# Length of the PE clock warm-up at the start of a raw-Bass non-local attention kernel

A Trainium2 kernel in raw Bass, reviewed for correctness before it was run.

## The reference

~~~python
import numpy as np
import jax
import jax.numpy as jnp
def _softmax(x, axis=-1):
    return jax.nn.softmax(x, axis=axis)
def _gelu(x):
    return jax.nn.gelu(x, approximate=True)
def _silu(x):
    return jax.nn.silu(x)
def _sigmoid(x):
    return jax.nn.sigmoid(x)
def _layernorm(x, axis=-1, eps=1e-05):
    m = jnp.mean(x, axis=axis, keepdims=True)
    v = jnp.var(x, axis=axis, keepdims=True)
    return (x - m) / jnp.sqrt(v + eps)
def _scatter_add(tgt, idx, src, axis=0):
    return tgt.at[idx].add(src)
def _segment_sum(src, seg, n):
    return jax.ops.segment_sum(src, seg, n)
kernel_name = 'mk_conv_seq_d1_conv_nchw256_r2_31b3e3'
def setup_inputs(seed: int=0):
    np.random.seed(seed)
    _w = jnp.asarray
    def _rec_inputs():
        import jax
        import jax.numpy as jnp
        _gk = jax.random.key(seed)
        x = 7.22e-05 + 1 * jax.random.normal(jax.random.fold_in(_gk, 1), (8, 128, 32, 32), jnp.float32)
        return x
    x = _rec_inputs()
    def _L0_conv_setup():
        import jax, jax.numpy as jnp
        import numpy as np
        BN_EPS = 1e-05
        key = jax.random.key(seed)
        ks = jax.random.split(key, 8)
        B, C, H, W = (8, 128, 32, 32)
        Ci = 64
        s_in = 1.0 / np.sqrt(C)
        s_int = 1.0 / np.sqrt(Ci)
        return {'x': jax.random.normal(ks[0], (B, C, H, W), jnp.float32), 'w_g': jax.random.normal(ks[1], (Ci, C), jnp.float32) * s_in, 'b_g': jnp.zeros((Ci,), jnp.float32), 'w_theta': jax.random.normal(ks[2], (Ci, C), jnp.float32) * s_in, 'b_theta': jnp.zeros((Ci,), jnp.float32), 'w_phi': jax.random.normal(ks[3], (Ci, C), jnp.float32) * s_in, 'b_phi': jnp.zeros((Ci,), jnp.float32), 'w_out': jax.random.normal(ks[4], (C, Ci), jnp.float32) * s_int, 'b_out': jnp.zeros((C,), jnp.float32), 'bn_gamma': jnp.ones((C,), jnp.float32), 'bn_beta': jnp.zeros((C,), jnp.float32), 'bn_mean': jnp.zeros((C,), jnp.float32), 'bn_var': jnp.ones((C,), jnp.float32)}
    _L0_conv_all = _L0_conv_setup()
    _L0_conv_in = {k: v for k, v in _L0_conv_all.items() if k in ('w_g', 'b_g', 'w_theta', 'b_theta', 'w_phi', 'b_phi', 'w_out', 'b_out', 'bn_gamma', 'bn_beta', 'bn_mean', 'bn_var')}
    del _L0_conv_all
    return {'x': x, 'L0_conv_w_g': _L0_conv_in['w_g'], 'L0_conv_b_g': _L0_conv_in['b_g'], 'L0_conv_w_theta': _L0_conv_in['w_theta'], 'L0_conv_b_theta': _L0_conv_in['b_theta'], 'L0_conv_w_phi': _L0_conv_in['w_phi'], 'L0_conv_b_phi': _L0_conv_in['b_phi'], 'L0_conv_w_out': _L0_conv_in['w_out'], 'L0_conv_b_out': _L0_conv_in['b_out'], 'L0_conv_bn_gamma': _L0_conv_in['bn_gamma'], 'L0_conv_bn_beta': _L0_conv_in['bn_beta'], 'L0_conv_bn_mean': _L0_conv_in['bn_mean'], 'L0_conv_bn_var': _L0_conv_in['bn_var']}
def reference(x, L0_conv_w_g, L0_conv_b_g, L0_conv_w_theta, L0_conv_b_theta, L0_conv_w_phi, L0_conv_b_phi, L0_conv_w_out, L0_conv_b_out, L0_conv_bn_gamma, L0_conv_bn_beta, L0_conv_bn_mean, L0_conv_bn_var):
    import jax
    import jax.numpy as jnp
    def _L0_conv_ref(x, w_g, b_g, w_theta, b_theta, w_phi, b_phi, w_out, b_out, bn_gamma, bn_beta, bn_mean, bn_var):
        import jax, jax.numpy as jnp
        import numpy as np
        BN_EPS = 1e-05
        B, C, H, W = x.shape
        Ci = w_g.shape[0]
        N = H * W
        g = (jnp.einsum('bchw,oc->bhwo', x, w_g) + b_g).reshape(B, N, Ci)
        theta = (jnp.einsum('bchw,oc->bhwo', x, w_theta) + b_theta).reshape(B, N, Ci)
        phi = (jnp.einsum('bchw,oc->bohw', x, w_phi) + b_phi[:, None, None]).reshape(B, Ci, N)
        att = jax.nn.softmax(jnp.einsum('bnc,bcm->bnm', theta, phi), axis=-1)
        y = jnp.einsum('bnm,bmc->bnc', att, g).reshape(B, H, W, Ci)
        out = jnp.einsum('bhwc,oc->bohw', y, w_out) + b_out[:, None, None]
        inv = bn_gamma / jnp.sqrt(bn_var + BN_EPS)
        out = out * inv[:, None, None] + (bn_beta - bn_mean * inv)[:, None, None]
        return x + out
    def _gn(v, G=32, eps=1e-05):
        B_, C_, H_, W_ = v.shape
        g = v.reshape(B_, G, C_ // G, H_, W_)
        m = jnp.mean(g, axis=(2, 3, 4), keepdims=True)
        s = jnp.var(g, axis=(2, 3, 4), keepdims=True)
        return ((g - m) / jnp.sqrt(s + eps)).reshape(v.shape)
    def _ln_c(v, eps=1e-06):
        m = jnp.mean(v, axis=1, keepdims=True)
        s = jnp.var(v, axis=1, keepdims=True)
        return (v - m) / jnp.sqrt(s + eps)
    def _ln_t(v, eps=1e-05):
        m = jnp.mean(v, axis=-1, keepdims=True)
        s = jnp.var(v, axis=-1, keepdims=True)
        return (v - m) / jnp.sqrt(s + eps)
    def _to_tokens(v):
        B_, C_, H_, W_ = v.shape
        return v.reshape(B_, C_, H_ * W_).transpose(0, 2, 1)
    def _from_tokens(t, like):
        B_, C_, H_, W_ = like.shape
        return t.transpose(0, 2, 1).reshape(B_, C_, H_, W_)
    x = _L0_conv_ref(x, L0_conv_w_g, L0_conv_b_g, L0_conv_w_theta, L0_conv_b_theta, L0_conv_w_phi, L0_conv_b_phi, L0_conv_w_out, L0_conv_b_out, L0_conv_bn_gamma, L0_conv_bn_beta, L0_conv_bn_mean, L0_conv_bn_var)
    return x
_drawn_inputs = setup_inputs
def setup_inputs(seed=0):
    import zlib
    import numpy as np
    out = dict(_drawn_inputs(seed))
    spreads = {'L0_conv_b_g': (0.0, 0.1),
     'L0_conv_b_theta': (0.0, 0.1),
     'L0_conv_b_phi': (0.0, 0.1),
     'L0_conv_b_out': (0.0, 0.1),
     'L0_conv_bn_gamma': (1.0, 0.2),
     'L0_conv_bn_beta': (0.0, 0.1),
     'L0_conv_bn_mean': (0.0, 0.1),
     'L0_conv_bn_var': (1.0, 0.2)}
    factors = {}
    for name, (base, spread) in spreads.items():
        noise = np.random.default_rng([zlib.crc32(name.encode()), seed]).standard_normal(out[name].shape)
        drawn = base * np.exp(spread * noise) if base else spread * noise
        out[name] = jnp.asarray(drawn.astype(out[name].dtype))
    for name, factor in factors.items():
        out[name] = (out[name] * factor).astype(out[name].dtype)
    return out
~~~

## The kernel before

This version passed the check below.

~~~python
def build_nonlocal_attention(nc, x, w_tp_t, w_g_t, w_out_t, channel_vectors, out):
    from contextlib import ExitStack
    import concourse.bass as bass
    from concourse import mybir
    F32 = mybir.dt.float32
    F32R = mybir.dt.float32r
    F16 = mybir.dt.float16
    ALU = mybir.AluOpType
    ACT = mybir.ActivationFunctionType
    AX = mybir.AxisListType
    B, C, H, W = x.shape
    N = H * W
    CI = w_g_t.shape[1]
    P = 128
    BANK = 512
    EPS = 1e-5
    PROB_SCALE = 2.0 ** 15
    G_TOP = 2.0 ** 14
    G_LEAST = 1e-30
    MT = N // P
    TILES = B * MT
    HALF_TILES = BANK // P
    HALVES = TILES // HALF_TILES
    PER_IMAGE = N // BANK
    STEPS = 2 * MT
    LAG = 4
    FIRST_G_LATER = 3
    STACKS = 6
    PROB_RING = 4
    WARM_UP = 10
    LAST_PIECES = (slice(0, BANK - P), slice(BANK - P, BANK))
    FIRST_ORDER = ((0, 0), (1, 0), (1, 1), (0, 1))
    assert (C, CI, MT, PER_IMAGE, HALF_TILES) == (P, P // 2, 8, 2, 4) and B % 2 == 0
    x_v = x.rearrange("b c h w -> c b (h w)")
    out_v = out.rearrange("b c h w -> c b (h w)")
    with ExitStack() as ctx:
        def sbuf(name, shape, dt):
            return ctx.enter_context(nc.sbuf_tensor(name, shape, dt))
        def psum(name, shape, dt=F32):
            return ctx.enter_context(nc.psum_tensor(name, shape, dt))
        def sem(name):
            return ctx.enter_context(nc.semaphore(name))
        w_tp = sbuf("w_tp", [P, 4 * CI], F32)
        wg = sbuf("wg", [P, CI], F32)
        w_tp_hi = sbuf("w_tp_hi", [P, P], F32R)
        w_tp_lo = sbuf("w_tp_lo", [P, P], F32R)
        wout = sbuf("wout", [P, C + 1], F32)
        vec = sbuf("vec", [P, 8], F32)
        ident = sbuf("ident", [P, P], F32)
        warm = sbuf("warm", [P, P], F32)
        table_probe = sbuf("table_probe", [P, 1], F32)
        bn = sbuf("bn", [P, 8], F32)
        BIAS_TP, BIAS_TT, BIAS_PP, B_OUT, GAMMA, BETA, MEAN, VAR = (vec[:, i:i + 1] for i in range(8))
        VAR_EPS, STD, RSTD, INV, MEAN_INV, BETA_SHIFT, BIAS_SUM, SHIFT = (bn[:, i:i + 1] for i in range(8))
        x_in = [sbuf(f"x_in{i}", [P, N], F32) for i in range(2)]
        x_hi = sbuf("x_hi", [P, N], F32R)
        x_lo = sbuf("x_lo", [P, N], F32R)
        qk = sbuf("qk", [P, N], F32)
        hi = sbuf("hi", [P, N], F32R)
        lo = sbuf("lo", [P, N], F32R)
        theta_hl = [sbuf(f"theta_hl{i}", [P, N], F32R) for i in range(2)]
        phi_hh = [sbuf(f"phi_hh{i}", [P, N], F32R) for i in range(2)]
        phi_ll = [sbuf(f"phi_ll{i}", [P, N], F32R) for i in range(2)]
        g_channels = sbuf("g_channels", [P, BANK], F32)
        g_raw = sbuf("g_raw", [P, MT, CI], F32)
        g_scaled = sbuf("g_scaled", [P, MT, CI], F32)
        g_parts = [sbuf(f"g_parts{i}", [P, MT, 2 * CI], F16) for i in range(2)]
        g_peak = sbuf("g_peak", [P, 2], F32)
        g_peak_all = sbuf("g_peak_all", [P, 2], F32)
        g_unit = sbuf("g_unit", [P, 2], F32)
        g_factor = sbuf("g_factor", [P, 2], F32)
        y_unit = sbuf("y_unit", [P, 2], F32)
        resid = [sbuf(f"resid{i}", [P, N], F32) for i in range(2)]
        probs = [sbuf(f"probs{i}", [P, N], F32) for i in range(PROB_RING)]
        neg_max = sbuf("neg_max", [P, STEPS], F32)
        row_sum = sbuf("row_sum", [P, STEPS], F32)
        inv_sum = sbuf("inv_sum", [P, STEPS], F32)
        pt_hi = [sbuf(f"pt_hi{i}", [P, MT, BANK], F16) for i in range(2)]
        pt_lo = [sbuf(f"pt_lo{i}", [P, MT, BANK], F16) for i in range(2)]
        y_norm = sbuf("y_norm", [P, BANK], F32)
        ps_scores = [psum(f"ps_scores{i}", [P, N]) for i in range(2)]
        ps_flip = [psum(f"ps_flip{i}", [P, BANK]) for i in range(2)]
        ps_y = psum("ps_y", [P, BANK])
        ps_misc = psum("ps_misc", [P, BANK])
        w_tp_in = sem("w_tp_in")
        w_g_in = sem("w_g_in")
        w_out_in = sem("w_out_in")
        vectors_in = sem("vectors_in")
        x_arrived = [[sem(f"x_arrived{i}{c}") for c in range(PER_IMAGE)] for i in range(2)]
        stacked = [sem(f"stacked{i}") for i in range(2)]
        stored = [sem(f"stored{i}") for i in range(2)]
        ident_zero = sem("ident_zero")
        ident_ready = sem("ident_ready")
        warm_ready = sem("warm_ready")
        bn_step = sem("bn_step")
        bn_std = sem("bn_std")
        g_bias_ready = sem("g_bias_ready")
        shift_ready = sem("shift_ready")
        first_proj = sem("first_proj")
        first_hi = sem("first_hi")
        first_lo = sem("first_lo")
        w_hi_ready = sem("w_hi_ready")
        w_lo_ready = sem("w_lo_ready")
        x_hi_ready = sem("x_hi_ready")
        x_lo_ready = sem("x_lo_ready")
        proj_ready = sem("proj_ready")
        proj_out = sem("proj_out")
        hi_ready = sem("hi_ready")
        lo_ready = sem("lo_ready")
        g_ready = sem("g_ready")
        g_channels_out = sem("g_channels_out")
        g_flipped = sem("g_flipped")
        g_out = sem("g_out")
        g_peak_ready = sem("g_peak_ready")
        g_peak_everywhere = sem("g_peak_everywhere")
        g_unit_ready = sem("g_unit_ready")
        g_factor_ready = sem("g_factor_ready")
        g_hi_ready = sem("g_hi_ready")
        g_scaled_ready = sem("g_scaled_ready")
        g_split = sem("g_split")
        resid_ready = sem("resid_ready")
        scores_ready = sem("scores_ready")
        max_ready = sem("max_ready")
        probs_ready = sem("probs_ready")
        flipped = sem("flipped")
        pt_hi_ready = sem("pt_hi_ready")
        pt_lo_ready = sem("pt_lo_ready")
        y_ready = sem("y_ready")
        inv_sum_ready = sem("inv_sum_ready")
        probs_scaled = sem("probs_scaled")
        y_unit_ready = sem("y_unit_ready")
        y_scaled = sem("y_scaled")
        conv_ready = sem("conv_ready")
        result_ready = sem("result_ready")
        block = ctx.enter_context(nc.Block())
        def tile_at(it, k):
            return it * STEPS + k
        def half_at(it, k):
            return it * (STEPS // HALF_TILES) + k // HALF_TILES
        def image_at(it, k):
            return it * (STEPS // MT) + k // MT
        def exists(index, count):
            return not isinstance(index, int) or 0 <= index < count
        def wait(eng, semaphore, value):
            if not isinstance(value, int) or value > 0:
                eng.wait_ge(semaphore, value)
        def tile_is(it, k, t):
            return isinstance(it, int) and tile_at(it, k) == t
        def is_first(image):
            return isinstance(image, int) and image == 0
        def g_step(image, j):
            return j + FIRST_G_LATER if is_first(image) else j
        def run_steps(eng, step, head=MT):
            turns = (TILES - head - MT) // STEPS
            for k in range(head):
                step(0, k)
            with eng.Fori(0, turns) as it:
                for k in range(head, head + STEPS):
                    step(it, k)
            for k in range(head, TILES - turns * STEPS + LAG):
                step(turns, k)
        @block.sync
        def _(sp):
            def load_x(b, r):
                for c in range(PER_IMAGE):
                    cols = slice(c * BANK, (c + 1) * BANK)
                    src = x_v[:, b, cols] if isinstance(b, int) else x_v[:, bass.ds(b, 1), cols]
                    sp.dma_start(x_in[r][:, cols], src).then_inc(x_arrived[r][c], 16)
            load_x(0, 0)
            sp.dma_start(wg[:, :], w_g_t).then_inc(w_g_in, 16)
            sp.dma_start(wout[0:CI, :], w_out_t).then_inc(w_out_in, 16)
            sp.dma_start(wout[CI:P, :], w_out_t).then_inc(w_out_in, 16)
            load_x(1, 1)
            def store(it, k):
                h = half_at(it, k)
                if not exists(h, HALVES):
                    return
                part = (k // HALF_TILES) % PER_IMAGE
                ring = (k // MT) % 2
                sp.wait_ge(result_ready, h + 1)
                cols = slice(part * BANK, (part + 1) * BANK)
                dst = out_v[:, image_at(it, k), cols] if isinstance(h, int) else \
                    out_v[:, bass.ds(image_at(it, k), 1), cols]
                sp.dma_start(dst, resid[ring][:, cols]).then_inc(stored[ring], 16)
            def restack(target, to, source, start, r):
                sp.dma_start(target[to:to + CI, :].bitcast(F32),
                             source[start:start + CI, :].bitcast(F32)).then_inc(stacked[r], 16)
            def image(it, k):
                b, r = image_at(it, k), (k // MT) % 2
                store(it, k - 2 * MT + HALF_TILES)
                if exists(b + 2, B):
                    sp.wait_ge(g_ready, b + 1)
                    sp.wait_ge(resid_ready, b + 1)
                    load_x(b + 2, r)
                if exists(b + 1, B):
                    sp.wait_ge(hi_ready, b + 1)
                    restack(theta_hl[1 - r], 0, hi, 0, 1 - r)
                    restack(phi_hh[1 - r], 0, hi, CI, 1 - r)
                    restack(phi_hh[1 - r], CI, hi, CI, 1 - r)
                store(it, k - MT)
                if exists(b + 1, B):
                    sp.wait_ge(lo_ready, 2 * b + 2)
                    restack(theta_hl[1 - r], CI, lo, 0, 1 - r)
                    restack(phi_ll[1 - r], 0, lo, CI, 1 - r)
                    restack(phi_ll[1 - r], CI, lo, CI, 1 - r)
            image(0, 0)
            image(0, MT)
            with sp.Fori(1, B // 2 - 1) as it:
                image(it, 0)
                image(it, MT)
            image(B // 2 - 1, 0)
            image(B // 2 - 1, MT)
            store(B // 2, -2 * MT + HALF_TILES)
            store(B // 2, -MT)
            for n, piece in enumerate(LAST_PIECES):
                sp.wait_ge(result_ready, HALVES + n)
                cols = slice(N - BANK + piece.start, N - BANK + piece.stop)
                sp.dma_start(out_v[:, B - 1, cols], resid[1][:, cols]).then_inc(stored[1], 16)
            sp.wait_ge(stored[0], 16 * HALVES // 2)
            sp.wait_ge(stored[1], 16 * (HALVES // 2 + 1))
        @block.gpsimd
        def _(pool):
            nc.gpsimd.memset(ident[:, :], 0.0).then_inc(ident_zero, 1)
            pool.wait_ge(ident_zero, 1)
            nc.gpsimd.affine_select(out=ident[:, :], in_=ident[:, :], compare_op=ALU.not_equal, fill=1.0,
                                    base=0, pattern=[[-1, P]], channel_multiplier=1).then_inc(ident_ready, 1)
            level = pool.alloc_register("level")
            def hold(semaphore, value):
                if not isinstance(value, int):
                    pool.reg_mov(level, value)
                    pool.wait_ge(ident_ready, 1)
                    pool.wait_ge(semaphore, level)
                elif value > 0:
                    pool.wait_ge(semaphore, value)
            def step(it, k):
                b, j, r = image_at(it, k), k % MT, k // MT % 2
                t = tile_at(it, k - 1)
                if exists(t, TILES):
                    p = probs[(k - 1) % PROB_RING]
                    at = (k - 1) % STEPS
                    hold(inv_sum_ready, t + 1)
                    nc.gpsimd.tensor_scalar(out=p[:, :], in0=p[:, :], scalar1=inv_sum[:, at:at + 1],
                                            scalar2=1.0, op0=ALU.mult, op1=ALU.mult).then_inc(probs_scaled, 1)
                if tile_is(it, k, 1):
                    spread_peak(0, 0)
                if j == g_step(b, 0) and exists(b, B):
                    hold(g_factor_ready, b + 1)
                    nc.gpsimd.tensor_scalar(out=g_parts[r][:, :, 0:CI], in0=g_raw[:, :, :],
                                            scalar1=g_factor[:, r:r + 1], scalar2=1.0,
                                            op0=ALU.mult, op1=ALU.mult).then_inc(g_hi_ready, 1)
                    nc.gpsimd.tensor_scalar(out=g_scaled[:, :, :], in0=g_raw[:, :, :],
                                            scalar1=g_factor[:, r:r + 1], scalar2=1.0,
                                            op0=ALU.mult, op1=ALU.mult).then_inc(g_scaled_ready, 1)
                if j == g_step(b, 1) and exists(b, B):
                    hold(g_hi_ready, b + 1)
                    hold(g_scaled_ready, b + 1)
                    nc.gpsimd.tensor_tensor(g_parts[r][:, :, CI:2 * CI], g_scaled[:, :, :],
                                            g_parts[r][:, :, 0:CI], ALU.subtract).then_inc(g_split, 1)
                if j == 2 and exists(b + 1, B):
                    hold(proj_out, 2 * b + 2)
                    if exists(b - 1, B) or not isinstance(b, int):
                        hold(stacked[r], it * 16 * STACKS + 16 * STACKS * ((k // MT + 1) // 2))
                    nc.gpsimd.tensor_scalar(out=hi[:, :], in0=qk[:, :], scalar1=1.0, scalar2=0.0,
                                            op0=ALU.mult, op1=ALU.add).then_inc(hi_ready, 1)
                if j in (3, 4) and exists(b + 1, B):
                    cols = slice((j - 3) * BANK, (j - 2) * BANK)
                    hold(hi_ready, b + 1)
                    nc.gpsimd.tensor_tensor(lo[:, cols], qk[:, cols], hi[:, cols].bitcast(F32),
                                            ALU.subtract).then_inc(lo_ready, 1)
                if j == 5 and exists(b + 2, B):
                    hold(g_ready, b + 2)
                    split_x(it * 16 + 16 * (k // STEPS + 2), r, 0)
                if j in (6, 7) and exists(b + 2, B):
                    split_x(b + 2, r, j - 5)
                if j == 1 and exists(b, B):
                    hold(shift_ready, 1)
                    for c in range(PER_IMAGE):
                        hold(x_arrived[r][c], it * 16 + 16 * (k // STEPS + 1))
                    hold(stored[r], it * 16 * PER_IMAGE + 16 * PER_IMAGE * (k // STEPS))
                    nc.gpsimd.tensor_scalar(out=resid[r][:, :], in0=x_in[r][:, :], scalar1=SHIFT, scalar2=1.0,
                                            op0=ALU.add, op1=ALU.mult).then_inc(resid_ready, 1)
                if j == 7 and exists(b + 1, B):
                    spread_peak(b + 1, 1 - r)
            def split_x(count, r, part):
                if part == 0:
                    for c in range(PER_IMAGE):
                        hold(x_arrived[r][c], count)
                    nc.gpsimd.tensor_scalar(out=x_hi[:, :], in0=x_in[r][:, :], scalar1=1.0, scalar2=0.0,
                                            op0=ALU.mult, op1=ALU.add).then_inc(x_hi_ready, 1)
                else:
                    cols = slice((part - 1) * BANK, part * BANK)
                    hold(x_hi_ready, count)
                    nc.gpsimd.tensor_tensor(x_lo[:, cols], x_in[r][:, cols], x_hi[:, cols].bitcast(F32),
                                            ALU.subtract).then_inc(x_lo_ready, 1)
            def spread_peak(b, r):
                hold(g_peak_ready, b + 1)
                nc.gpsimd.partition_all_reduce(g_peak_all[:, r:r + 1], g_peak[:, r:r + 1], P,
                                               bass.bass_isa.ReduceOp.max).then_inc(g_peak_everywhere, 1)
            theta_phi = w_tp[:, CI:3 * CI]
            pool.wait_ge(w_tp_in, 16)
            nc.gpsimd.tensor_scalar(out=w_tp_hi[:, :], in0=theta_phi, scalar1=1.0, scalar2=0.0,
                                    op0=ALU.mult, op1=ALU.add).then_inc(w_hi_ready, 1)
            pool.wait_ge(w_hi_ready, 1)
            nc.gpsimd.tensor_tensor(w_tp_lo[:, :], theta_phi, w_tp_hi[:, :].bitcast(F32),
                                    ALU.subtract).then_inc(w_lo_ready, 1)
            split_x(16, 1, 0)
            split_x(1, 1, 1)
            split_x(1, 1, 2)
            run_steps(pool, step, head=STEPS)
        @block.scalar
        def _(act):
            def evacuate_g(b, source, target):
                wait(act, g_split, b)
                nc.scalar.activation(target, source, ACT.Copy).then_inc(g_out, 1)
            def scale_y(h, r, source, cols):
                act.wait_ge(y_ready, h + 1)
                nc.scalar.activation(y_norm[:, cols], source, ACT.Copy,
                                     scale=y_unit[:, r:r + 1]).then_inc(y_scaled, 1)
            act.dma_start(w_tp[:, :], w_tp_t).then_inc(w_tp_in, 16)
            act.dma_start(vec[:, :], channel_vectors).then_inc(vectors_in, 16)
            act.wait_ge(bn_step, 1)
            nc.scalar.activation(STD, VAR_EPS, ACT.Sqrt).then_inc(bn_std, 1)
            act.wait_ge(bn_std, 1)
            nc.scalar.activation(table_probe[:, :], STD, ACT.Exp)
            for n, (is_phi, c) in enumerate(FIRST_ORDER):
                cols = slice(c * BANK, (c + 1) * BANK)
                target, bias = ((theta_hl[0], BIAS_TT), (phi_hh[0], BIAS_PP))[is_phi]
                act.wait_ge(first_proj, n + 1)
                nc.scalar.activation(target[:, cols], ps_scores[1 - is_phi][:, cols], ACT.Identity,
                                     bias=bias).then_inc(first_hi, 1)
            act.wait_ge(g_ready, 1)
            evacuate_g(0, ps_flip[0][:, :], g_raw[:, :, :].rearrange("p t c -> p (t c)"))
            def step(it, k):
                image, j = image_at(it, k), k % MT
                if j in (1, 2) and exists(image + 1, B):
                    c = j - 1
                    act.wait_ge(proj_ready, 2 * image + c + 1)
                    wait(act, lo_ready, 2 * image)
                    nc.scalar.activation(qk[:, c * BANK:(c + 1) * BANK], ps_misc[:, :], ACT.Identity,
                                         bias=BIAS_TP).then_inc(proj_out, 1)
                h = half_at(it, k - 10)
                if j % HALF_TILES == 2 and exists(h, HALVES - 2):
                    act.wait_ge(y_unit_ready, image_at(it, k - 10) + 1)
                    scale_y(h, (k - 10) // MT % 2, ps_y[:, :], slice(0, BANK))
                if tile_is(it, k, TILES + 1):
                    scale_y(HALVES - 2, 1, ps_y[:, :], slice(0, BANK))
                if j == 4 and exists(image + 1, B):
                    act.wait_ge(g_ready, image + 2)
                    nc.scalar.activation(g_channels[:, :], ps_misc[:, :], ACT.Copy).then_inc(g_channels_out, 1)
                if j == 5 and exists(image + 1, B):
                    act.wait_ge(g_flipped, image + 1)
                    evacuate_g(image + 1, ps_misc[:, :].rearrange("p (a c i) -> p a c i", c=PER_IMAGE, i=CI),
                               g_raw[:, :, :].rearrange("p (c a) i -> p a c i", c=PER_IMAGE))
                t = tile_at(it, k - 2)
                if exists(t, TILES):
                    slot, ring = (k - 2) % HALF_TILES, (k - 2) // HALF_TILES % 2
                    if slot == 0:
                        wait(act, y_ready, half_at(it, k - 2) - 1)
                    for c in range(2):
                        act.wait_ge(flipped, 2 * t + c + 1)
                        nc.scalar.activation(
                            pt_hi[ring][:, c * HALF_TILES:(c + 1) * HALF_TILES, slot * P:(slot + 1) * P],
                            ps_flip[c][:, :].rearrange("p (a n) -> p a n", n=P),
                            ACT.Copy, scale=PROB_SCALE).then_inc(pt_hi_ready, 1)
                t = tile_at(it, k)
                if exists(t, TILES):
                    act.wait_ge(max_ready, t + 1)
                    wait(act, flipped, 2 * (t - PROB_RING) + 2)
                    nc.scalar.activation(probs[k % PROB_RING][:, :], ps_scores[k % 2][:, :], ACT.Exp,
                                         bias=neg_max[:, k % STEPS:k % STEPS + 1],
                                         accum_out=row_sum[:, k % STEPS:k % STEPS + 1]).then_inc(probs_ready, 1)
            run_steps(act, step)
            act.wait_ge(conv_ready, HALVES - 1)
            scale_y(HALVES - 1, 1, ps_y[:, LAST_PIECES[0]], LAST_PIECES[0])
            scale_y(HALVES, 1, ps_scores[0][:, 0:P], LAST_PIECES[1])
        @block.vector
        def _(dve):
            nc.vector.memset(warm[:, :], 0.0).then_inc(warm_ready, 1)
            dve.wait_ge(vectors_in, 16)
            nc.vector.tensor_scalar(out=VAR_EPS, in0=VAR, scalar1=EPS, scalar2=None,
                                    op0=ALU.add).then_inc(bn_step, 1)
            dve.wait_ge(bn_std, 1)
            nc.vector.reciprocal(RSTD, STD).then_inc(bn_step, 1)
            dve.wait_ge(bn_step, 2)
            nc.vector.tensor_tensor(INV, GAMMA, RSTD, ALU.mult).then_inc(bn_step, 1)
            dve.wait_ge(bn_step, 3)
            nc.vector.tensor_tensor(MEAN_INV, MEAN, INV, ALU.mult).then_inc(bn_step, 1)
            dve.wait_ge(bn_step, 4)
            nc.vector.tensor_tensor(BETA_SHIFT, BETA, MEAN_INV, ALU.subtract).then_inc(bn_step, 1)
            for n, (is_phi, c) in enumerate(FIRST_ORDER):
                cols = slice(c * BANK, (c + 1) * BANK)
                high, target, bias, rows = ((theta_hl[0], theta_hl[0], BIAS_TT, slice(CI, P)),
                                            (phi_hh[0], phi_ll[0], BIAS_PP, slice(0, P)))[is_phi]
                dve.wait_ge(first_hi, n + 1)
                nc.vector.scalar_tensor_tensor(out=target[rows, cols], in0=ps_scores[1 - is_phi][rows, cols],
                                               scalar=bias[rows, :], in1=high[rows, cols].bitcast(F32),
                                               op0=ALU.add, op1=ALU.subtract).then_inc(first_lo, 1)
            def peak_of_g(b, r):
                dve.wait_ge(g_out, b + 1)
                wait(dve, g_peak_everywhere, b - 1)
                nc.vector.tensor_reduce(out=g_peak[:, r:r + 1], in_=g_raw[:, :, :], op=ALU.max, axis=AX.XY,
                                        apply_absolute_value=True).then_inc(g_peak_ready, 1)
            def row_maximum(t, k):
                dve.wait_ge(scores_ready, t + 1)
                nc.vector.tensor_reduce(out=neg_max[:, k % STEPS:k % STEPS + 1], in_=ps_scores[k % 2][:, :],
                                        op=ALU.max, axis=AX.X, negate=True).then_inc(max_ready, 1)
            def add_residual(h, target, source):
                dve.wait_ge(conv_ready, h + 1)
                nc.vector.scalar_tensor_tensor(out=target, in0=source, scalar=INV, in1=target,
                                               op0=ALU.mult, op1=ALU.add).then_inc(result_ready, 1)
            row_maximum(0, 0)
            dve.wait_ge(g_bias_ready, 1)
            nc.vector.tensor_tensor(BIAS_SUM, ps_flip[1][:, 0:1], B_OUT, ALU.add).then_inc(bn_step, 1)
            dve.wait_ge(bn_step, 6)
            nc.vector.scalar_tensor_tensor(out=SHIFT, in0=BIAS_SUM, scalar=INV, in1=BETA_SHIFT,
                                           op0=ALU.mult, op1=ALU.add).then_inc(shift_ready, 1)
            def step(it, k):
                image, j = image_at(it, k), k % MT
                t = tile_at(it, k - 1)
                if exists(t, TILES):
                    at = (k - 1) % STEPS
                    dve.wait_ge(probs_ready, t + 1)
                    nc.vector.reciprocal(inv_sum[:, at:at + 1], row_sum[:, at:at + 1]).then_inc(inv_sum_ready, 1)
                h = half_at(it, k - 11)
                if j % HALF_TILES == 3 and exists(h, HALVES - 2):
                    ring, part = (k - 11) // MT % 2, (k - 11) // HALF_TILES % PER_IMAGE
                    dve.wait_ge(resid_ready, image_at(it, k - 11) + 1)
                    add_residual(h, resid[ring][:, part * BANK:(part + 1) * BANK], ps_misc[:, :])
                if tile_is(it, k, 1):
                    peak_of_g(0, 0)
                if j == 6 and exists(image + 1, B):
                    peak_of_g(image + 1, (k // MT + 1) % 2)
                if j == (2 if is_first(image) else 0) and exists(image, B):
                    r = k // MT % 2
                    dve.wait_ge(g_peak_everywhere, image + 1)
                    nc.vector.tensor_scalar(out=g_unit[:, r:r + 1], in0=g_peak_all[:, r:r + 1],
                                            scalar1=G_LEAST, scalar2=1.0 / G_TOP,
                                            op0=ALU.max, op1=ALU.mult).then_inc(g_unit_ready, 1)
                    dve.wait_ge(g_unit_ready, image + 1)
                    nc.vector.reciprocal(g_factor[:, r:r + 1], g_unit[:, r:r + 1]).then_inc(g_factor_ready, 1)
                    nc.vector.tensor_scalar(out=y_unit[:, r:r + 1], in0=g_unit[:, r:r + 1],
                                            scalar1=1.0 / PROB_SCALE, scalar2=None,
                                            op0=ALU.mult).then_inc(y_unit_ready, 1)
                t = tile_at(it, k - 2)
                if exists(t, TILES):
                    slot, ring = (k - 2) % HALF_TILES, (k - 2) // HALF_TILES % 2
                    for c in range(2):
                        where = (slice(None), slice(c * HALF_TILES, (c + 1) * HALF_TILES),
                                 slice(slot * P, (slot + 1) * P))
                        dve.wait_ge(pt_hi_ready, 2 * t + c + 1)
                        nc.vector.scalar_tensor_tensor(
                            out=pt_lo[ring][where], in0=ps_flip[c][:, :].rearrange("p (a n) -> p a n", n=P),
                            scalar=PROB_SCALE, in1=pt_hi[ring][where],
                            op0=ALU.mult, op1=ALU.subtract).then_inc(pt_lo_ready, 1)
                t = tile_at(it, k + 1)
                if exists(t, TILES):
                    row_maximum(t, k + 1)
            run_steps(dve, step)
            dve.wait_ge(resid_ready, B)
            add_residual(HALVES - 2, resid[1][:, 0:BANK], ps_misc[:, :])
            add_residual(HALVES - 1, resid[1][:, BANK:N - P], ps_scores[1][:, 0:BANK - P])
            add_residual(HALVES, resid[1][:, N - P:N], ps_scores[0][:, BANK:BANK + P])
        @block.tensor
        def _(pe):
            def project(weights, c, r, arrived, target, done):
                pe.wait_ge(x_arrived[r][c], arrived)
                nc.tensor.matmul(target, weights, x_in[r][:, c * BANK:(c + 1) * BANK],
                                 start=True, stop=True).then_inc(done, 1)
            def first_g(tiles):
                for m in tiles:
                    last = nc.tensor.matmul(ps_flip[0][:, m * CI:(m + 1) * CI], x_in[0][:, m * P:(m + 1) * P],
                                            wg[:, :], start=True, stop=True)
                return last
            def scores(t, it, k):
                r, cols = k // MT % 2, slice(k % MT * P, (k % MT + 1) * P)
                if k % MT == 0 and not (isinstance(t, int) and t == 0):
                    pe.wait_ge(stacked[r], it * 16 * STACKS + 16 * STACKS * ((k // MT + 1) // 2))
                if isinstance(t, int) and t < 2:
                    pe.wait_ge(first_lo, (len(FIRST_ORDER) - 1, len(FIRST_ORDER))[t])
                wait(pe, probs_ready, t - 1)
                for n, phi in enumerate((phi_hh[r], phi_ll[r])):
                    for c in range(PER_IMAGE):
                        cc = slice(c * BANK, (c + 1) * BANK)
                        last = nc.tensor.matmul(ps_scores[k % 2][:, cc], theta_hl[r][:, cols], phi[:, cc],
                                                start=(n == 0), stop=(n == 1))
                last.then_inc(scores_ready, 1)
            def weighted_sum(quarters, ring, r, target, to, cols):
                g = g_parts[r]
                for quarter in quarters:
                    for m in (2 * quarter, 2 * quarter + 1):
                        nc.tensor.matmul(target[:, to], g[:, m, :], pt_hi[ring][:, m, cols],
                                         start=(m == 0), stop=False, skip_group_check=True)
                    for side in range(2):
                        m = 2 * quarter + side
                        last = nc.tensor.matmul(target[side * CI:(side + 1) * CI, to], g[:, m, 0:CI],
                                                pt_lo[ring][:, m, cols], start=False, stop=(m >= MT - 2),
                                                skip_group_check=True)
                if quarters[-1] == HALF_TILES - 1:
                    last.then_inc(y_ready, 1)
            def convolve(h, target, cols):
                pe.wait_ge(y_scaled, h + 1)
                nc.tensor.matmul(target, wout[:, 0:C], y_norm[:, cols],
                                 start=True, stop=True).then_inc(conv_ready, 1)
            pe.wait_ge(warm_ready, 1)
            for _ in range(WARM_UP):
                nc.tensor.matmul(ps_y[:, 0:P], warm[:, :], warm[:, :], start=True, stop=True)
            pe.wait_ge(w_tp_in, 16)
            for is_phi, c in FIRST_ORDER:
                project(w_tp[:, 2 * CI * is_phi:2 * CI * (is_phi + 1)], c, 0, 16,
                        ps_scores[1 - is_phi][:, c * BANK:(c + 1) * BANK], first_proj)
            pe.wait_ge(w_g_in, 16)
            first_g(range(MT // 2))
            scores(0, 0, 0)
            first_g(range(MT // 2, MT)).then_inc(g_ready, 1)
            pe.wait_ge(w_out_in, 32)
            nc.tensor.matmul(ps_flip[1][:, 0:1], wout[0:CI, 0:C], wout[0:CI, C:C + 1],
                             start=True, stop=True).then_inc(g_bias_ready, 1)
            pe.wait_ge(ident_ready, 1)
            def step(it, k):
                image, j = image_at(it, k), k % MT
                t = tile_at(it, k - 2)
                if exists(t, TILES):
                    pe.wait_ge(probs_scaled, t + 1)
                    for c in range(2):
                        if isinstance(t, int) and t == 0:
                            pe.wait_ge(*((g_out, 1), (shift_ready, 1))[c])
                        wait(pe, pt_lo_ready, 2 * t + c - 1)
                        for a in range(HALF_TILES):
                            m = c * HALF_TILES + a
                            last = nc.tensor.transpose(ps_flip[c][:, a * P:(a + 1) * P],
                                                       probs[(k - 2) % PROB_RING][:, m * P:(m + 1) * P],
                                                       ident[:, :])
                        last.then_inc(flipped, 1)
                t = tile_at(it, k + 1)
                if exists(t, TILES):
                    scores(t, it, k + 1)
                image, j = image_at(it, k), k % MT
                more = exists(image + 1, B)
                if j in (0, 1) and more:
                    if j == 0:
                        if isinstance(image, int) and image == 0:
                            pe.wait_ge(w_lo_ready, 1)
                        pe.wait_ge(x_lo_ready, 2 * image + 2)
                    else:
                        pe.wait_ge(proj_out, 2 * image + 1)
                    cols = slice(j * BANK, (j + 1) * BANK)
                    for n, (w, xs) in enumerate(((w_tp_hi, x_hi), (w_tp_lo, x_hi), (w_tp_hi, x_lo))):
                        last = nc.tensor.matmul(ps_misc[:, :], w[:, :], xs[:, cols],
                                                start=(n == 0), stop=(n == 2))
                    last.then_inc(proj_ready, 1)
                h = half_at(it, k - 10)
                if j % HALF_TILES == 2 and exists(h, HALVES - 2):
                    if more:
                        pe.wait_ge(*((proj_out, 2 * image + 2) if j == 2 else (g_out, image + 2)))
                    else:
                        wait(pe, result_ready, h)
                    convolve(h, ps_misc[:, :], slice(0, BANK))
                if j == 3 and more:
                    wait(pe, proj_out, 2 * image + 2)
                    wait(pe, result_ready, 2 * image - 1)
                    for c in range(PER_IMAGE):
                        last = nc.tensor.matmul(ps_misc[c * CI:(c + 1) * CI, :], wg[:, :],
                                                x_in[(k // MT + 1) % 2][:, c * BANK:(c + 1) * BANK],
                                                start=True, stop=True, skip_group_check=True)
                    last.then_inc(g_ready, 1)
                if j == 4 and more:
                    pe.wait_ge(g_channels_out, image + 1)
                    for a in range(HALF_TILES):
                        last = nc.tensor.transpose(ps_misc[:, a * P:(a + 1) * P],
                                                   g_channels[:, a * P:(a + 1) * P], ident[:, :])
                    last.then_inc(g_flipped, 1)
                h, quarter = half_at(it, k - 6), (k - 6) % HALF_TILES
                if exists(h, HALVES - 2):
                    if quarter == 0:
                        pe.wait_ge(pt_lo_ready, 2 * HALF_TILES * h + 2 * HALF_TILES)
                        pe.wait_ge(g_split, image_at(it, k - 6) + 1)
                        wait(pe, y_scaled, h)
                    weighted_sum((quarter,), (k - 6) // HALF_TILES % 2, (k - 6) // MT % 2,
                                 ps_y, slice(0, BANK), slice(0, BANK))
                if tile_is(it, k, TILES - 2):
                    pe.wait_ge(pt_lo_ready, 2 * (TILES - HALF_TILES))
                    pe.wait_ge(g_split, B)
                    pe.wait_ge(y_scaled, HALVES - 2)
                for tile, quarters in ((TILES - 2, (0,)), (TILES - 1, (1, 2)), (TILES, (3,))):
                    if tile_is(it, k, tile):
                        weighted_sum(quarters, 0, 1, ps_y, slice(0, BANK), slice(0, BANK))
            run_steps(pe, step)
            whole = tuple(range(HALF_TILES))
            pe.wait_ge(result_ready, HALVES - 2)
            convolve(HALVES - 2, ps_misc[:, :], slice(0, BANK))
            pe.wait_ge(pt_lo_ready, 2 * TILES - 2)
            weighted_sum(whole, 1, 1, ps_y, LAST_PIECES[0], LAST_PIECES[0])
            pe.wait_ge(pt_lo_ready, 2 * TILES)
            pe.wait_ge(probs_ready, TILES)
            weighted_sum(whole, 1, 1, ps_scores[0], slice(0, P), LAST_PIECES[1])
            convolve(HALVES - 1, ps_scores[1][:, 0:BANK - P], LAST_PIECES[0])
            convolve(HALVES, ps_scores[0][:, BANK:BANK + P], LAST_PIECES[1])
def kernel(x, L0_conv_w_g, L0_conv_b_g, L0_conv_w_theta, L0_conv_b_theta, L0_conv_w_phi, L0_conv_b_phi,
           L0_conv_w_out, L0_conv_b_out, L0_conv_bn_gamma, L0_conv_bn_beta, L0_conv_bn_mean, L0_conv_bn_var):
    import concourse.bacc as bacc
    import numpy as np
    from concourse import mybir
    from concourse.bass_utils import run_bass_kernel_spmd
    def rows(*parts):
        return np.ascontiguousarray(np.stack([np.asarray(p) for p in parts], axis=1))
    theta, phi = np.asarray(L0_conv_w_theta), np.asarray(L0_conv_w_phi)
    w_tp_t = np.ascontiguousarray(np.concatenate([theta, theta, phi, phi]).T)
    w_g_t = np.ascontiguousarray(np.asarray(L0_conv_w_g).T)
    w_out_t = np.ascontiguousarray(np.concatenate([np.asarray(L0_conv_w_out).T,
                                                   np.asarray(L0_conv_b_g)[:, None]], axis=1))
    b_theta, b_phi = np.asarray(L0_conv_b_theta), np.asarray(L0_conv_b_phi)
    vectors = rows(np.concatenate([b_theta, b_phi]), np.concatenate([b_theta, b_theta]),
                   np.concatenate([b_phi, b_phi]), L0_conv_b_out, L0_conv_bn_gamma,
                   L0_conv_bn_beta, L0_conv_bn_mean, L0_conv_bn_var)
    arrays = {"x_in_dram": np.ascontiguousarray(x), "w_tp_t_dram": w_tp_t, "w_g_t_dram": w_g_t,
              "w_out_t_dram": w_out_t, "vectors_dram": vectors}
    nc = bacc.Bacc("TRN2", target_bir_lowering=False, num_devices=1)
    args = [nc.dram_tensor(name, a.shape, mybir.dt.from_np(a.dtype), kind="ExternalInput").ap()
            for name, a in arrays.items()]
    shape = arrays["x_in_dram"].shape
    out = nc.dram_tensor("out_dram", shape, mybir.dt.float32, kind="ExternalOutput").ap()
    build_nonlocal_attention(nc, *args, out)
    return run_bass_kernel_spmd(nc, [arrays], core_ids=[0]).results[0]["out_dram"]
~~~

## The change

The kernel computes theta/phi/g projections, softmax attention, the output projection, batch norm and the residual for eight images, with hand-placed semaphores across the five engines. While the first loads are in flight, PE multiplies a zeroed tile into an otherwise idle PSUM bank, so that its clock gate opens before real work arrives. This version issues three of those dummy matmuls instead of ten, so that they do not delay the first projections.

~~~diff
--- before.py
+++ after.py
@@ -26,9 +26,9 @@
     LAG = 4
     FIRST_G_LATER = 3
     STACKS = 6
     PROB_RING = 4
-    WARM_UP = 10
+    WARM_UP = 3
     LAST_PIECES = (slice(0, BANK - P), slice(BANK - P, BANK))
     FIRST_ORDER = ((0, 0), (1, 0), (1, 1), (0, 1))
     assert (C, CI, MT, PER_IMAGE, HALF_TILES) == (P, P // 2, 8, 2, 4) and B % 2 == 0
     x_v = x.rearrange("b c h w -> c b (h w)")
~~~

## The check

The check is the build for the chip, then a run in the instruction-level simulator with its race detector on. The run must end, and the outputs must be finite and agree with the reference within bounds. The ways it can end:

A. it passes
B. a data race: two accesses to the same memory (SBUF, PSUM or DRAM) that nothing orders, a PSUM bank conflict among them
C. a semaphore race: a wait that different increments can meet, or an increment or clear that is not ordered with a wait and can change what the wait sees
D. deadlock or hang: instructions wait on each other for ever, whether the build finds the cycle, the simulator stops, or the run times out
E. NaN or inf turns up in an output or on the way
F. wrong values: finite, but they differ from the reference by more than the check allows
G. a read of memory that was never written or still holds another tile's data, or an access out of bounds
H. the build refuses the kernel: no space, an operand or instruction that the hardware rules do not allow, or a check of the builder such as low-precision accumulation
I. the chip stops the program with an error

## The review, before the run

The edit changes one constant, `WARM_UP`. Its only use is `for _ in range(WARM_UP)` in the tensor block. The question is whether anything depended on the number, or on the time, of those matmuls.

**Bank `ps_y`.** The dummies write `ps_y[:, 0:P]` with `start=True, stop=True`, and nothing reads that result.
- The next writer is `weighted_sum`, also on PE and later in program order. Its first matmul of each half uses `start=(m == 0)` over all 512 columns and 128 partitions. It therefore clears the written-bits of the whole bank and overwrites the data. No state from the dummies survives, whether there are three or ten.
- The first reader is `scale_y` on ACT, behind `act.wait_ge(y_ready, h + 1)`. `y_ready` is raised only by the last matmul of a completed half or, for the last half, of each of its two pieces.
- The six PSUM tensors take 2+2+1+1+1+1 = 8 banks, so `ps_y` has its own bank.

**Operand `warm`.** DVE writes it once, with `.then_inc(warm_ready, 1)`. PE waits with `pe.wait_ge(warm_ready, 1)`, and the tile is never rewritten. Three reads are as well ordered as ten.

**Semaphore counts.** The dummies carry no `then_inc`, so no semaphore total moves.
- `first_proj` still gets 4 increments against waits 1 to 4.
- `first_lo` gets 4 against waits 3 and 4.
- `result_ready` gets 14 + 3 = 17 against a last wait of `HALVES + 1` = 17.
- `stored[0]` ends at 16·8. `stored[1]` ends at 16·9, made of seven ordinary stores and two last pieces. Both match the final waits.

**Earlier arrival of PE.** This is the place that deserves the least trust, because seven fewer matmuls may let PE run ahead in the prologue. Each early PE access has its own wait:
- Projections: `w_tp_in` at 16, then `x_arrived[0][c]` at 16 for each column half. Each of these semaphores has one load in flight.
- `first_g`: `w_g_in` at 16. Both halves of `x_in[0]` were already awaited by the four projections.
- `scores(0, 0, 0)` overwrites `ps_scores[0]`. It waits for `first_lo` 3, which covers theta half 0 and both phi halves. DVE raises that after `first_hi`, so both readers of that tensor are finished.
- `scores(1, …)` overwrites `ps_scores[1]` after `first_lo` 4.
- The bias matmul waits for `w_out_in` at 32, the sum of both loads, and writes `ps_flip[1]`, which has no earlier user.
- The first transposes wait for `g_out` 1 before `ps_flip[0]` and `shift_ready` 1 before `ps_flip[1]`. The ACT and DVE reads are therefore over.
- `pe.wait_ge(ident_ready, 1)` protects the identity, which GpSimd writes.
- The next image's projection waits for `w_lo_ready` and `x_lo_ready` 2. Both follow the corresponding high parts through GpSimd's own waits.

None of these orders relies on elapsed time. A detector that follows semaphores sees the same edges as before.

**Steady state.** `run_steps`, the rings for `probs`, `pt_hi` and `pt_lo`, and the `Fori` loops are untouched. They do not refer to the constant. No wait cycle can appear, because only instructions without an increment were removed.

**Build limits, shapes, numerics.** Allocation, dtypes and instruction forms are unchanged. The removed instructions wrote zeros that were always overwritten, so the arithmetic leading to the output is identical. No uninitialised read is exposed: later reads of `ps_y` cover only columns written by `weighted_sum`.

**Speed.** The Trainium skill's TensorE page says that the clock gate responds to about 3.4 µs of sustained activity, not to a count. Three matmuls may leave the first projections at the slow clock. That affects time only.

The remaining risk is an old hazard that shows only with a different prologue timing. The prologue waits above leave no such gap.

A 96%, B 1.5%, C 0.7%, D 0.5%, E 0.2%, F 0.4%, G 0.3%, H 0.3%, I 0.1%

Forecast: A.

## The result

The version passed the check.

## An earlier try

An earlier version of this change failed with a data race:

~~~text
PsumBankConflict: PSUM bank conflict (core 0): PE WRITE(ps_misc) and the earlier DVE READ(ps_misc) both use PSUM bank 7, partitions 0-31, and nothing orders them: the earlier instruction is DVE instruction #82 and engine PE is only synchronized with DVE instructions through #81. Two engines may not access one 2048-byte PSUM bank within the same 32-partition quadrant at the same time, reads included and whether or not their bytes overlap (here partitions 0-127 on DVE and 0-127 on PE): the bank is one single-ported RAM per partition and the hardware does not arbitrate. On trn2 the NEFF runs to completion and NRT reports TRAINIUM_NC_ERROR_TYPE_PSUM_COLLISION (NRT_EXEC_COMPLETED_WITH_ERR, code 1004), a colliding read can return corrupted data and a colliding Activation or DVE write is mostly dropped; measured for every pairing of a PE write, an Activation read or write and a DVE read or write in one block, clean across quadrants and across banks. Order the two with a semaphore wait, or put them on different banks. (neuron-cc's scheduler fences such pairs, in a pass concourse does not run; Tile serializes the accesses to each PSUM bank.)
[cut]
~~~

From that version to this one:

~~~diff
--- before.py
+++ after.py
@@ -27,7 +27,7 @@
     FIRST_G_LATER = 3
     STACKS = 6
     PROB_RING = 4
-    WARM_UP = 10
+    WARM_UP = 3
     LAST_PIECES = (slice(0, BANK - P), slice(BANK - P, BANK))
     FIRST_ORDER = ((0, 0), (1, 0), (1, 1), (0, 1))
     assert (C, CI, MT, PER_IMAGE, HALF_TILES) == (P, P // 2, 8, 2, 4) and B % 2 == 0
@@ -421,6 +421,11 @@
                     at = (k - 1) % STEPS
                     dve.wait_ge(probs_ready, t + 1)
                     nc.vector.reciprocal(inv_sum[:, at:at + 1], row_sum[:, at:at + 1]).then_inc(inv_sum_ready, 1)
+                h = half_at(it, k - 11)
+                if j % HALF_TILES == 3 and exists(h, HALVES - 2):
+                    ring, part = (k - 11) // MT % 2, (k - 11) // HALF_TILES % PER_IMAGE
+                    dve.wait_ge(resid_ready, image_at(it, k - 11) + 1)
+                    add_residual(h, resid[ring][:, part * BANK:(part + 1) * BANK], ps_misc[:, :])
                 if tile_is(it, k, 1):
                     peak_of_g(0, 0)
                 if j == 6 and exists(image + 1, B):
@@ -447,11 +452,6 @@
                             out=pt_lo[ring][where], in0=ps_flip[c][:, :].rearrange("p (a n) -> p a n", n=P),
                             scalar=PROB_SCALE, in1=pt_hi[ring][where],
                             op0=ALU.mult, op1=ALU.subtract).then_inc(pt_lo_ready, 1)
-                h = half_at(it, k - 11)
-                if j % HALF_TILES == 3 and exists(h, HALVES - 2):
-                    ring, part = (k - 11) // MT % 2, (k - 11) // HALF_TILES % PER_IMAGE
-                    dve.wait_ge(resid_ready, image_at(it, k - 11) + 1)
-                    add_residual(h, resid[ring][:, part * BANK:(part + 1) * BANK], ps_misc[:, :])
                 t = tile_at(it, k + 1)
                 if exists(t, TILES):
                     row_maximum(t, k + 1)
~~~

## Why

**The changed constant.** `WARM_UP` is used only in `for _ in range(WARM_UP)`. Those matmuls raise no semaphore, so going from ten to three moves no count and removes no ordering edge.
- Their operand is ordered by `pe.wait_ge(warm_ready, 1)`.
- They write `ps_y[:, 0:P]`, and the next writer is `weighted_sum`, later on the same engine. Its first matmul has `start=(m == 0)` over the whole bank, so it overwrites whatever the dummies left.
- The first reader, `scale_y`, waits for `y_ready`, which is raised only by the last matmul of a finished sum (a half or, for the last half, each of its two pieces).

**The thin place is `ps_misc`, in the unchanged code.** DVE reads it in `add_residual` at steps with `j % HALF_TILES == 3`. PE overwrites it one step after `j == 7`, with the next projection at `j == 0`. That projection names only `pe.wait_ge(x_lo_ready, 2 * image + 2)` (plus `w_lo_ready` for image 0). GpSimd raises `x_lo_ready`, and it says nothing about this read. The order comes from the transposes earlier in the same PE step: `wait(pe, pt_lo_ready, 2 * t + c - 1)`.

Worked at the first occurrence:
- In DVE step 15, `add_residual` reads half (15 − 11) / 4 = 1.
- The same step writes `pt_lo` for tile 13.
- In PE step 16 the transposes handle tile 14. With c = 1 they wait for `pt_lo_ready` 28, which is both halves of tiles 0 to 13.
- In the passing code `add_residual` stands before those `pt_lo` writes. DVE has then finished it when 28 is reached.

**The slip that breaks it was run.** The earlier try had `WARM_UP = 10`, and its `add_residual` block stood after the `pt_lo` loop. Apart from that block's position it equals the kernel before the change, which passed. The position therefore made the race, not the warm-up.

The message fits by count. Take DVE instructions from 1, leaving out waits:
- The prologue, up to `SHIFT`, is 13.
- Steps 0 to 7 add 1, 3, 7, 4, 4, 4, 5 and 4, giving 45.
- Steps 8 to 14 add 7, 4, 4, 5, 4, 4 and 5, giving 78.
- Step 15 is then the reciprocal 79, `pt_lo` 80 and 81, `add_residual` 82.

The tool says that PE was "only synchronized with DVE instructions through #81", and that the unordered read is "DVE instruction #82". The wait for 28 ends exactly at the second `pt_lo`, 81. In the passing order `add_residual` is 80 and the same wait reaches 82.

No other wait in PE step 16 fills the gap. `probs_scaled` 15 reaches the reciprocal 79. `probs_ready` 16 reaches, through `max_ready` 16, the row maximum of tile 15 at the end of step 14.

**The other reuses of `ps_misc` after a residual read are explicit.** With no next image, `convolve` stands behind `wait(pe, result_ready, h)`, and the one after the loops behind `result_ready` at `HALVES - 2`. At `j == 3` the g projection waits for `wait(pe, result_ready, 2 * image - 1)`. `add_residual` of that step handles half 2·image − 2 and raises the count to that value. That reuse does not depend on where the block stands in the step.

**Not settled.** The printed part of the message names PE's write only by tensor, bank and partitions, so the projection at step 16 is identified by the count. No run compares times, so whether three dummies serve better than ten is open. An explicit `result_ready` wait before the `j == 0` projection would remove the dependence of this read on statement order (not run).

## On a chip

The pass does not show what three dummy matmuls do to speed: the Trainium skill's TensorE page says that the PE clock opens after about 3.4 µs of sustained activity in a free-running window, so the effect of the count can vary from run to run. By the code, no ordering or value depends on that clock; no chip run is shown.

## The review in hindsight

The forecast was right. The steps that decided it were "The dummies carry no `then_inc`, so no semaphore total moves" and the point that the first `weighted_sum` starts with `start=(m == 0)` over the whole bank. (The review says this of each half; the last half writes only `LAST_PIECES[0]` of `ps_y`, and only those columns are read.) Together with the wait on `warm_ready` they show that the number of dummies changes no semaphore count, ordering edge or value.

It placed its doubt where the change acts. It named the prologue as the place that "deserves the least trust" and closed the loops with "`run_steps`, the rings for `probs`, `pt_hi` and `pt_lo`, and the `Fori` loops are untouched". For this one-constant change to a passing kernel that is enough. But `ps_misc`, the bank with the most kinds of use, was never traced.

The earlier try shows that the narrow margin lies there. The `j == 0` projection has no wait of its own on the residual read and leans on a `pt_lo_ready` wait made for `ps_flip`. Listing the readers of `ps_misc` and asking which PE wait covers each would have found that from the code. The shown race needs a block moved inside a steady-state step, which this diff does not do.

## What to carry to other kernels

When instructions that raise no semaphore are added or removed, check what they read and write, who touches those bytes (in PSUM, that bank) before and after, and whether any of them carries a wait that later code leans on. When a block is moved inside an engine's step, list every semaphore raised between its old and new place: another engine's wait on one of them may have been ordering the block's accesses by program order alone. For each reuse of a PSUM bank, name the wait that covers each earlier reader, and prefer one on the reader's own increment, since a wait made for another buffer may stop covering it when statements move.
